# Attention stage buffering: a third count buffer, a 28-slot score ring, the relocated transposed input, and staged clearing of the count table

A Trainium2 kernel in raw Bass, reviewed for correctness before it was run.

## The reference

~~~python
import numpy as np
import jax
import jax.numpy as jnp
def _softmax(x, axis=-1):
    return jax.nn.softmax(x, axis=axis)
def _gelu(x):
    return jax.nn.gelu(x, approximate=True)
def _silu(x):
    return jax.nn.silu(x)
def _sigmoid(x):
    return jax.nn.sigmoid(x)
def _layernorm(x, axis=-1, eps=1e-05):
    m = jnp.mean(x, axis=axis, keepdims=True)
    v = jnp.var(x, axis=axis, keepdims=True)
    return (x - m) / jnp.sqrt(v + eps)
def _scatter_add(tgt, idx, src, axis=0):
    return tgt.at[idx].add(src)
def _segment_sum(src, seg, n):
    return jax.ops.segment_sum(src, seg, n)
kernel_name = 'mk_gnn_resnorm_d2_gnn_r32_d7b6f4'
def setup_inputs(seed: int=0):
    np.random.seed(seed)
    _w = jnp.asarray
    def _rec_inputs():
        import jax
        import jax.numpy as jnp
        _gk = jax.random.key(seed)
        x = -0.0005121 + 1.001 * jax.random.normal(jax.random.fold_in(_gk, 1), (3125, 64), jnp.float32)
        src = jax.random.randint(jax.random.fold_in(_gk, 2), (100000,), 0, 3125, jnp.int32)
        dst = jax.random.randint(jax.random.fold_in(_gk, 3), (100000,), 0, 3125, jnp.int32)
        _o = jnp.argsort(dst, stable=True)
        src = src[_o]
        dst = dst[_o]
        edge_attr_16 = jax.random.uniform(jax.random.fold_in(_gk, 11), (100000, 16), jnp.float32, 0.0, 1)
        return (x, src, dst, edge_attr_16)
    x, src, dst, edge_attr_16 = _rec_inputs()
    def _L0_gnn_setup():
        import jax, jax.numpy as jnp
        import numpy as np
        N_ATOMS = 50000
        N_PAIRS = 25000
        F = 64
        R = 16
        N_RES = 3
        def ssp(x):
            return jax.nn.softplus(x) - jnp.log(2.0).astype(x.dtype)
        key = jax.random.key(seed)
        ks = jax.random.split(key, 16)
        s = 0.1
        return {'atomic_embedding': jax.random.normal(ks[0], (N_ATOMS, F), jnp.float32), 'f_ij': jax.random.uniform(ks[1], (N_PAIRS, R), jnp.float32), 'pair_indices': jax.random.randint(ks[2], (2, N_PAIRS), 0, N_ATOMS, jnp.int32), 'W_att': jax.random.normal(ks[3], (F, R), jnp.float32) * s, 'W_i': jax.random.normal(ks[4], (F, F), jnp.float32) * s, 'b_i': jnp.zeros((F,), jnp.float32), 'W_j': jax.random.normal(ks[5], (F, F), jnp.float32) * s, 'b_j': jnp.zeros((F,), jnp.float32), 'W_v': jax.random.normal(ks[6], (F, F), jnp.float32) * s, 'b_v': jnp.zeros((F,), jnp.float32), 'res_dense_W': jax.random.normal(ks[7], (N_RES, F, F), jnp.float32) * s, 'res_dense_b': jnp.zeros((N_RES, F), jnp.float32), 'res_res_W': jax.random.normal(ks[8], (N_RES, F, F), jnp.float32) * s, 'res_res_b': jnp.zeros((N_RES, F), jnp.float32), 'gate': jnp.ones((F,), jnp.float32)}
    _L0_gnn_all = _L0_gnn_setup()
    _L0_gnn_in = {k: v for k, v in _L0_gnn_all.items() if k in ('W_att', 'W_i', 'b_i', 'W_j', 'b_j', 'W_v', 'b_v', 'res_dense_W', 'res_dense_b', 'res_res_W', 'res_res_b', 'gate')}
    del _L0_gnn_all
    def _L1_gnn_setup():
        import jax, jax.numpy as jnp
        import numpy as np
        N, E, D, H, C = (50000, 25000, 64, 2, 64)
        def _transformer_conv(x, src, dst, wq, bq, wk, bk, wv, bv, ws, bs):
            n = x.shape[0]
            q = (x @ wq + bq).reshape(n, H, C)
            k = (x @ wk + bk).reshape(n, H, C)
            v = (x @ wv + bv).reshape(n, H, C)
            qi = q[dst]
            kj = k[src]
            vj = v[src]
            alpha = jnp.einsum('ehc,ehc->eh', qi, kj) / jnp.sqrt(jnp.asarray(C, x.dtype))
            amax = jax.ops.segment_max(alpha, dst, num_segments=n)
            amax = jnp.where(jnp.isfinite(amax), amax, 0.0)
            ex = jnp.exp(alpha - amax[dst])
            denom = jax.ops.segment_sum(ex, dst, num_segments=n)
            a = ex / (denom[dst] + 1e-16)
            out = jax.ops.segment_sum(a[:, :, None] * vj, dst, num_segments=n)
            out = out.mean(axis=1)
            return out + x @ ws + bs
        key = jax.random.key(seed)
        ks = jax.random.split(key, 20)
        x = jax.random.normal(ks[0], (N, D), dtype=jnp.float32)
        edge_index = jax.random.randint(ks[1], (2, E), 0, N, dtype=jnp.int64)
        s = 1.0 / np.sqrt(D)
        def lin(k, din, dout):
            return jax.random.uniform(k, (din, dout), jnp.float32, -s, s)
        inp = {'x': x, 'edge_index': edge_index}
        i = 2
        for l, din in ((1, D), (2, C)):
            for nm, dout in (('wq', H * C), ('wk', H * C), ('wv', H * C), ('ws', C)):
                inp[f'l{l}_{nm}'] = lin(ks[i], din, dout)
                i += 1
                inp[f"l{l}_{nm.replace('w', 'b')}"] = jnp.zeros((dout,), jnp.float32)
        return inp
    _L1_gnn_all = _L1_gnn_setup()
    _L1_gnn_in = {k: v for k, v in _L1_gnn_all.items() if k in ('l1_wq', 'l1_bq', 'l1_wk', 'l1_bk', 'l1_wv', 'l1_bv', 'l1_ws', 'l1_bs', 'l2_wq', 'l2_bq', 'l2_wk', 'l2_bk', 'l2_wv', 'l2_bv', 'l2_ws', 'l2_bs')}
    del _L1_gnn_all
    return {'x': x, 'src': src, 'dst': dst, 'edge_attr_16': edge_attr_16, 'L0_gnn_W_att': _L0_gnn_in['W_att'], 'L0_gnn_W_i': _L0_gnn_in['W_i'], 'L0_gnn_b_i': _L0_gnn_in['b_i'], 'L0_gnn_W_j': _L0_gnn_in['W_j'], 'L0_gnn_b_j': _L0_gnn_in['b_j'], 'L0_gnn_W_v': _L0_gnn_in['W_v'], 'L0_gnn_b_v': _L0_gnn_in['b_v'], 'L0_gnn_res_dense_W': _L0_gnn_in['res_dense_W'], 'L0_gnn_res_dense_b': _L0_gnn_in['res_dense_b'], 'L0_gnn_res_res_W': _L0_gnn_in['res_res_W'], 'L0_gnn_res_res_b': _L0_gnn_in['res_res_b'], 'L0_gnn_gate': _L0_gnn_in['gate'], 'L1_gnn_l1_wq': _L1_gnn_in['l1_wq'], 'L1_gnn_l1_bq': _L1_gnn_in['l1_bq'], 'L1_gnn_l1_wk': _L1_gnn_in['l1_wk'], 'L1_gnn_l1_bk': _L1_gnn_in['l1_bk'], 'L1_gnn_l1_wv': _L1_gnn_in['l1_wv'], 'L1_gnn_l1_bv': _L1_gnn_in['l1_bv'], 'L1_gnn_l1_ws': _L1_gnn_in['l1_ws'], 'L1_gnn_l1_bs': _L1_gnn_in['l1_bs'], 'L1_gnn_l2_wq': _L1_gnn_in['l2_wq'], 'L1_gnn_l2_bq': _L1_gnn_in['l2_bq'], 'L1_gnn_l2_wk': _L1_gnn_in['l2_wk'], 'L1_gnn_l2_bk': _L1_gnn_in['l2_bk'], 'L1_gnn_l2_wv': _L1_gnn_in['l2_wv'], 'L1_gnn_l2_bv': _L1_gnn_in['l2_bv'], 'L1_gnn_l2_ws': _L1_gnn_in['l2_ws'], 'L1_gnn_l2_bs': _L1_gnn_in['l2_bs']}
def reference(x, src, dst, edge_attr_16, L0_gnn_W_att, L0_gnn_W_i, L0_gnn_b_i, L0_gnn_W_j, L0_gnn_b_j, L0_gnn_W_v, L0_gnn_b_v, L0_gnn_res_dense_W, L0_gnn_res_dense_b, L0_gnn_res_res_W, L0_gnn_res_res_b, L0_gnn_gate, L1_gnn_l1_wq, L1_gnn_l1_bq, L1_gnn_l1_wk, L1_gnn_l1_bk, L1_gnn_l1_wv, L1_gnn_l1_bv, L1_gnn_l1_ws, L1_gnn_l1_bs, L1_gnn_l2_wq, L1_gnn_l2_bq, L1_gnn_l2_wk, L1_gnn_l2_bk, L1_gnn_l2_wv, L1_gnn_l2_bv, L1_gnn_l2_ws, L1_gnn_l2_bs):
    import jax
    import jax.numpy as jnp
    def _L0_gnn_ref(atomic_embedding, f_ij, pair_indices, W_att, W_i, b_i, W_j, b_j, W_v, b_v, res_dense_W, res_dense_b, res_res_W, res_res_b, gate):
        import jax, jax.numpy as jnp
        import numpy as np
        N_ATOMS = 50000
        N_PAIRS = 25000
        F = 64
        R = 16
        N_RES = 3
        def ssp(x):
            return jax.nn.softplus(x) - jnp.log(2.0).astype(x.dtype)
        x = atomic_embedding
        idx_i = pair_indices[0]
        idx_j = pair_indices[1]
        n_atoms = x.shape[0]
        xa = ssp(x)
        g = jnp.einsum('pr,fr->pf', f_ij, W_att)
        x_i = ssp(jnp.einsum('nf,gf->ng', xa, W_i) + b_i)
        x_j = ssp(jnp.einsum('nf,gf->ng', xa, W_j) + b_j)
        msg = x_j[idx_j] * g
        m = x_i + jax.ops.segment_sum(msg, idx_i, num_segments=n_atoms)
        for k in range(res_dense_W.shape[0]):
            h = ssp(jnp.einsum('nf,gf->ng', m, res_dense_W[k]) + res_dense_b[k])
            m = m + jnp.einsum('nf,gf->ng', h, res_res_W[k]) + res_res_b[k]
        m = ssp(m)
        return gate * x + jnp.einsum('nf,gf->ng', m, W_v) + b_v
    def _L1_gnn_ref(x, edge_index, l1_wq, l1_bq, l1_wk, l1_bk, l1_wv, l1_bv, l1_ws, l1_bs, l2_wq, l2_bq, l2_wk, l2_bk, l2_wv, l2_bv, l2_ws, l2_bs):
        import jax, jax.numpy as jnp
        import numpy as np
        N, E, D, H, C = (50000, 25000, 64, 2, 64)
        def _transformer_conv(x, src, dst, wq, bq, wk, bk, wv, bv, ws, bs):
            n = x.shape[0]
            q = (x @ wq + bq).reshape(n, H, C)
            k = (x @ wk + bk).reshape(n, H, C)
            v = (x @ wv + bv).reshape(n, H, C)
            qi = q[dst]
            kj = k[src]
            vj = v[src]
            alpha = jnp.einsum('ehc,ehc->eh', qi, kj) / jnp.sqrt(jnp.asarray(C, x.dtype))
            amax = jax.ops.segment_max(alpha, dst, num_segments=n)
            amax = jnp.where(jnp.isfinite(amax), amax, 0.0)
            ex = jnp.exp(alpha - amax[dst])
            denom = jax.ops.segment_sum(ex, dst, num_segments=n)
            a = ex / (denom[dst] + 1e-16)
            out = jax.ops.segment_sum(a[:, :, None] * vj, dst, num_segments=n)
            out = out.mean(axis=1)
            return out + x @ ws + bs
        src, dst = (edge_index[0], edge_index[1])
        h = _transformer_conv(x, src, dst, l1_wq, l1_bq, l1_wk, l1_bk, l1_wv, l1_bv, l1_ws, l1_bs)
        h = _transformer_conv(h, src, dst, l2_wq, l2_bq, l2_wk, l2_bk, l2_wv, l2_bv, l2_ws, l2_bs)
        return h
    edge_index = jnp.stack([src, dst])
    x = _layernorm(x + _L0_gnn_ref(x, edge_attr_16, edge_index, L0_gnn_W_att, L0_gnn_W_i, L0_gnn_b_i, L0_gnn_W_j, L0_gnn_b_j, L0_gnn_W_v, L0_gnn_b_v, L0_gnn_res_dense_W, L0_gnn_res_dense_b, L0_gnn_res_res_W, L0_gnn_res_res_b, L0_gnn_gate), axis=-1)
    x = _layernorm(x + _L1_gnn_ref(x, edge_index, L1_gnn_l1_wq, L1_gnn_l1_bq, L1_gnn_l1_wk, L1_gnn_l1_bk, L1_gnn_l1_wv, L1_gnn_l1_bv, L1_gnn_l1_ws, L1_gnn_l1_bs, L1_gnn_l2_wq, L1_gnn_l2_bq, L1_gnn_l2_wk, L1_gnn_l2_bk, L1_gnn_l2_wv, L1_gnn_l2_bv, L1_gnn_l2_ws, L1_gnn_l2_bs), axis=-1)
    return x
_drawn_inputs = setup_inputs
def setup_inputs(seed=0):
    import zlib
    import numpy as np
    out = dict(_drawn_inputs(seed))
    spreads = {'L0_gnn_b_i': (0.0, 0.545),
     'L0_gnn_b_j': (0.0, 0.1),
     'L0_gnn_b_v': (0.0, 0.1),
     'L0_gnn_res_dense_b': (0.0, 0.455),
     'L0_gnn_res_res_b': (0.0, 0.1),
     'L0_gnn_gate': (1.0, 0.2),
     'L1_gnn_l1_bq': (0.0, 0.8),
     'L1_gnn_l1_bk': (0.0, 0.8),
     'L1_gnn_l1_bv': (0.0, 0.1),
     'L1_gnn_l1_bs': (0.0, 0.1),
     'L1_gnn_l2_bq': (0.0, 0.8),
     'L1_gnn_l2_bk': (0.0, 0.8),
     'L1_gnn_l2_bv': (0.0, 0.1),
     'L1_gnn_l2_bs': (0.0, 0.1)}
    factors = {'L1_gnn_l1_wq': 3.473, 'L1_gnn_l1_wk': 3.438, 'L1_gnn_l2_wq': 8.0, 'L1_gnn_l2_wk': 8.0}
    for name, (base, spread) in spreads.items():
        noise = np.random.default_rng([zlib.crc32(name.encode()), seed]).standard_normal(out[name].shape)
        drawn = base * np.exp(spread * noise) if base else spread * noise
        out[name] = jnp.asarray(drawn.astype(out[name].dtype))
    for name, factor in factors.items():
        out[name] = (out[name] * factor).astype(out[name].dtype)
    return out
~~~

## The kernel before

This version passed the check below.

Parts that the change does not touch are left out, as marked.

~~~python
from contextlib import ExitStack
import concourse.bass as bass
from concourse import mybir
N = 3125
E = 100000
F = 64
R = 16
P = 125
NT = N // P
G = 8
EP = 128
EJ = -(-E // (EP * 2 * G)) * 2 * G
NG = EJ // G
SHORT = E // EP
LONGS = E - EP * SHORT
TAILG = SHORT // G
assert SHORT + 1 <= EJ and TAILG == NG - 1 and LONGS % 16 == 0
HALF = (NT + 1) // 2
HC = HALF * P
LC = HC // 5
CH = 7
LOADS = 2 * 7 + 2
BLK = 4
MW = 112
D = BLK * MW
ND = CH * D
ON = ND // MW
QN = 5
QUINTS = NT // QN
SLOTS = 30
LEAD = 4
BANKS = 6
EMPTY = 2.0 ** -60
GAP_SCALE = 4.09
GAP_BIAS = -97.2
assert ND >= N and D <= 512 and MW <= P and SLOTS % QN == 0
FILLS = 50
FILL = -(-(N * ND + 2 * EP) // (128 * FILLS))
HI = 5
LO = N // HI
LOW = LO + 7
PIECES = 3
BEHIND = 4
KC = N // 2
KEY0 = KC * (ND + 1)
EARLIER = 4 * EP
SPLIT = P // 16 * 16
BIG = 1e30
FLOOR = -1e20
HEADS = 2
EXP_LN_SET = 6
ATT = CH * NT
def build(nc, x, src, dst, edge_attr, W_att, W_i, b_i, W_j, b_j, W_v, b_v, rd_W, rd_b, rr_W, rr_b, gate,
          wq1, bq1, wk1, bk1, wv1, bv1, ws1, bs1, wq2, bq2, wk2, bk2, wv2, bv2, ws2, bs2, out):
    f32 = mybir.dt.float32
    f16 = mybir.dt.float16
    bf16 = mybir.dt.bfloat16
    i32 = mybir.dt.int32
    ALU = mybir.AluOpType
    ACT = mybir.ActivationFunctionType
    AX = mybir.AxisListType.X
    layers = [(wq1, bq1, wk1, bk1, wv1, bv1, ws1, bs1), (wq2, bq2, wk2, bk2, wv2, bv2, ws2, bs2)]
    xj_dram = nc.dram_tensor("xj_rows", [N, F], f32, kind="Internal").ap()
    cnt_dram = nc.dram_tensor("edge_counts", [128 * FILLS * FILL, 1], f32, kind="Internal").ap()
    cnt_fills = cnt_dram.rearrange("(p a b) o -> p a (b o)", p=128, a=FILLS)
    cnt_rows = cnt_dram[0:N * ND, :].rearrange("(t p d) o -> p t (d o)", p=P, t=NT)
    ctx = ExitStack()
    with ctx:
        ctx.enter_context(nc.allow_non_contiguous_dma(reason="short bias columns"))
        def sb(name, cols, dt=f32):
            return ctx.enter_context(nc.sbuf_tensor(name, [128, cols], dt))
        sems = {}
        def sem(name):
            if name not in sems:
                sems[name] = ctx.enter_context(nc.semaphore(name))
            return sems[name]
        T = sb("scores", SLOTS * HEADS * D)
        XH = sb("nodes_and_gaps", QN * D + ON * F)
        X1t, Ht = XH[:, 0:QN * D], XH[:, QN * D:QN * D + ON * F]
        SKt = sb("dense_weights", 9 * 128)
        hTt = sb("h_features", ND)
        qTt = sb("q_features", ND)
        kTt = sb("k_features", ND)
        Vt = sb("v_nodes", NT * HEADS * F)
        Rt = sb("running_max", HEADS * D)
        MBt = sb("max_of_targets", HEADS * D)
        CL = sb("counts_and_logs", 2 * QN * D)
        WL = sb("layer_weights", 128 + 128 + 128 + 64)
        BR = sb("bias_rows", 2 * 128 + 64)
        BC = sb("bias_columns", 18)
        ident = sb("identity", 128)
        identh = sb("identity16", 128, f16)
        small = sb("small", 224)
        halfc = sb("half_column", 1)
        kh = sb("keys16", 2 * G, f16)
        identk = sb("identity_scaled16", 128, f16)
        PS = ctx.enter_context(nc.psum_tensor("PS", [128, 8, 512], f32))
        def grid(t, a, off=0, b=None, parts=128):
            return t[0:parts, off:off + a * b].rearrange("p (a b) -> p a b", b=b)
        X = CL[0:P, 2000:2000 + (NT + 1) * F].rearrange("p (j h f) -> p j h f", h=2, f=F)
        X1 = X1t[0:P, 0:NT * F].rearrange("p (t f) -> p t f", f=F)
        H = Ht[0:P, 0:NT * F].rearrange("p (t f) -> p t f", f=F)
        BD = grid(SKt, 9, 0, 128)
        BDraw = grid(T, 9, 0, 128)
        xT2 = T[:, 25000:25000 + HC]
        M = kTt[:, 0:HC]
        Z = qTt[:, 0:HC]
        LG = Vt[:, 0:HC]
        XA = hTt[:, 0:HC]
        XJ = T[:, 1200:1200 + HC]
        XJn = grid(T, NT + 1, 3000, F, P)
        cfill = CL[:, 0:FILL]
        at = [5000]
        def take(n):
            at[0] += n
            return at[0] - n
        def taken(n):
            o = take(n)
            return T[:, o:o + n]
        def taken16(n, dt):
            return taken((n + 1) // 2).bitcast(dt)
        gx = [X1t[:, u * G * F:(u + 1) * G * F] for u in range(2)]
        f8 = [taken(G * R), taken(G * R)]
        fT = taken(EP)
        Wblk = taken(G * F)
        low = taken(3 * EP)
# ... lines 127 to 145 left out
        srch_all, dsth_all = taken16(EJ, f16), taken16(EJ, f16)
        assert at[0] <= 25000, at[0]
        srcf_all, dstf_all = cnt_all, trash_all
        sc = [0]
        def col(n):
            sc[0] += n
            assert sc[0] <= 192
            return small[:, sc[0] - n:sc[0]]
        moved, weight, los, keyc = (col(G) for _ in range(4))
        hi_is = col(HI * G).rearrange("p (k s) -> p k s", k=HI)
        hi_k = col(HI * G).rearrange("p (k s) -> p k s", k=HI)
        dcur = [col(G).bitcast(i32) for _ in range(2)]
        cidx = [col(G).bitcast(i32) for _ in range(2)]
        cnt = [col(G) for _ in range(2)]
        trash_i = col(2).bitcast(i32)
        trash = col(2)
        srch, dsth = kh[:, 0:G], kh[:, G:2 * G]
        sums = [PS[0:P, b, 0:HI * F].rearrange("p (h f) -> p h f", h=HI) for b in range(HI)]
        AGG = X
        Ts = T[0:P, :].rearrange("p (s h d) -> p s h d", s=SLOTS, h=HEADS)
        RM, MB = (t[0:P, :].rearrange("p (h d) -> p h d", h=HEADS) for t in (Rt, MBt))
        C5 = [CL[0:P, r * QN * D:(r + 1) * QN * D].rearrange("p (t d) -> p t d", t=QN) for r in range(2)]
        qT, kT = qTt[:, :], kTt[:, :]
        V = Vt[0:P, :].rearrange("p (t h c) -> p t h c", t=NT, h=HEADS)
        mrow = small[0:MW, 192:192 + BLK * HEADS]
        G5 = [XH[0:P, r * QN * D // 2:(r + 1) * QN * D // 2].bitcast(bf16).rearrange("p (t d) -> p t d", t=QN) for r in range(2)]
        DN, AOn = SKt[:, 0:D], SKt[:, D:2 * D]
        rec = DN
        minus = identk
        o = 2 * D
        head_of = SKt[:, o:o + 128]
        halves = SKt[:, o + 128:o + 192]
        ones = SKt[0:P, o + 192:o + 224]
        O = Ht[0:MW, :].rearrange("p (t f) -> p t f", t=ON)
        lnsum, lnvar = T[0:P, 9000:9000 + NT], T[0:P, 9100:9100 + NT]
        lnsq = grid(T, NT, 10000, F, P)
        osum, ovar = T[0:MW, 9000:9000 + ON], T[0:MW, 9100:9100 + ON]
        osq = grid(T, ON, 10000, F, MW)
        def rows_of(l):
            return slice(F * l, F * l + F)
        def wq_(l):
            return WL[rows_of(l), 0:128]
        def wk_(l):
# ... lines 189 to 196 left out
        def by_vector(c, i):
            return c == CH - 1 and i % QN in (1, 3, 4)
        shifts = {}
        for v in range(2):
# ... lines 201 to 211 left out
        AO, DEN = PS[:, 4, 0:D], PS[:, 5, 0:D]
# ... lines 213 to 224 left out
        def load_features(eng, g, u):
            for q, width, rows in edge_parts(edge_attr):
                v = rows.rearrange("(p j) r -> p (j r)", p=q.stop - q.start)
                n = G * R
                if isinstance(g, int) and g == TAILG:
                    n = (width - g * G) * R
                eng.dma_start(f8[u][q, 0:n], v[:, bass.ds(g * (G * R), n)]).then_inc(sem(f"f_loaded{u}"), 16)
        def load_weights(eng, h):
# ... lines 233 to 238 left out
            for i, b in enumerate((b_i, b_j, b_v, gate)):
                eng.dma_start(BC[q, i:i + 1], b.rearrange("(f o) -> f o", o=1)).then_inc(sem("weights_loaded"), 16)
            for i, b in ((4, rd_b), (7, rr_b)):
                eng.dma_start(BC[q, i:i + 3], b.rearrange("k f -> f k")).then_inc(sem("weights_loaded"), 16)
        block = ctx.enter_context(nc.Block())
        @block.sync
        def _(sp):
            xv = x.rearrange("(t p) f -> p t f", p=P)
            for q in (slice(0, SPLIT), slice(SPLIT, P)):
                sp.dma_start(X[q, :, 0, :], xv[q, 0:HALF, :]).then_inc(sem("x_loaded"), 16)
                sp.dma_start(X[q, 0:NT - HALF, 1, :], xv[q, HALF:NT, :]).then_inc(sem("x_loaded"), 16)
            load_weights(sp, 0)
            sp.wait_ge(sem("edges_padded"), 2)
            for a, dest in ((src, src_i), (dst, dst_i)):
                for q, width, keys in edge_parts(a):
                    sp.dma_start(dest[q, 0:width], keys.rearrange("(p j) -> p j", p=q.stop - q.start)
                                 ).then_inc(sem("edges_loaded"), 16)
            sp.dma_start(Watt, W_att).then_inc(sem("watt_loaded"), 16)
            for u in range(2):
                load_features(sp, u, u)
            sp.wait_ge(sem("fills_set"), 1)
            for a in range(FILLS):
                sp.dma_start(cnt_fills[:, a, :], cfill).then_inc(sem("counts_cleared"), 16)
            for l, (wq, bq, wk, bk, wv, bv, ws, bs) in enumerate(layers):
                for w, dest in ((wq, wq_(l)), (wk, wk_(l)), (wv, wv_(l)), (ws, ws_(l))):
                    sp.dma_start(dest, w).then_inc(sem("layer_weights"), 16)
                for b, i in ((bq, 12 + l), (bk, 14 + l)):
                    sp.dma_start(BC[:, i:i + 1], b.rearrange("(f o) -> f o", o=1)).then_inc(sem("layer_weights"), 16)
                sp.dma_start(BR[:, 128 * l:128 * l + 128], bv.rearrange("(o f) -> o f", o=1).to_broadcast([128, 128])).then_inc(sem("layer_weights"), 16)
            sp.dma_start(BC[F:128, 16:17], layers[0][7].rearrange("(f o) -> f o", o=1)).then_inc(sem("layer_weights"), 16)
            sp.dma_start(BR[:, 256:320], layers[1][7].rearrange("(o f) -> o f", o=1).to_broadcast([128, F])).then_inc(sem("layer_weights"), 16)
            sp.wait_ge(sem("count_added"), 16 * EJ)
            def load(k):
                c, g = k // QUINTS % CH, k % QUINTS
                if k >= 2:
                    sp.wait_ge(sem("scored"), QN * (k - 1))
                for q in (slice(0, SPLIT), slice(SPLIT, P)):
                    sp.dma_start(C5[k % 2][q], cnt_rows[q, g * QN:(g + 1) * QN, c * D:(c + 1) * D]).then_inc(sem(f"count_loaded{k % 2}"), 16)
            sp.wait_ge(sem("sum_blocks"), 1)
            for k in range(2 * CH * QUINTS):
                load(k)
            sp.wait_ge(sem("result_ready"), 1)
            full = N // MW
            sp.dma_start(out[0:full * MW, :].rearrange("(t p) f -> p t f", p=MW), O[:, 0:full, :]).then_inc(sem("stored"), 16)
            sp.dma_start(out[full * MW:N, :], O[0:N - full * MW, full, :]).then_inc(sem("stored"), 16)
            sp.wait_ge(sem("stored"), 32)
        @block.gpsimd
        def _(pool):
            nc.gpsimd.memset(BDraw, 0.0).then_inc(sem("bd_zeroed"), 1)
            nc.gpsimd.iota(src_i[:, SHORT:EJ], pattern=[[0, EJ - SHORT]], base=N, channel_multiplier=0).then_inc(sem("edges_padded"), 1)
            nc.gpsimd.memset(T[:, dst_o + SHORT:dst_o + EJ], 0.0).then_inc(sem("edges_padded"), 1)
            nc.gpsimd.memset(ident[:, :], 0.0).then_inc(sem("ident_zeroed"), 1)
            pool.wait_ge(sem("ident_zeroed"), 1)
            nc.gpsimd.affine_select(out=ident[:, :], in_=ident[:, :], compare_op=ALU.not_equal, fill=1.0, base=0,
                                    pattern=[[-1, 128]], channel_multiplier=1).then_inc(sem("ident_ready"), 1)
            nc.gpsimd.memset(Wblk, 0.0).then_inc(sem("wblk_zeroed"), 1)
            nc.gpsimd.memset(cfill, EMPTY).then_inc(sem("fills_set"), 1)
            nc.gpsimd.iota(iota_i, pattern=[[1, LOW]], base=0, channel_multiplier=0).then_inc(sem("iota_set"), 1)
            nc.gpsimd.memset(low, float(EARLIER)).then_inc(sem("low_set"), 1)
            pool.wait_ge(sem("low_set"), 1)
            nc.gpsimd.affine_select(out=low, in_=low, compare_op=ALU.is_gt, fill=1.0, base=EP,
                                    pattern=[[-1, 3 * EP]], channel_multiplier=1).then_inc(sem("low_ready"), 1)
            nc.gpsimd.iota(trash_i, pattern=[[EP, 2]], base=N * ND, channel_multiplier=1).then_inc(sem("trash_iota"), 1)
            def settled():
                pool.sem_inc(sem("pool_waited"), 1)
# ... lines 304 to 307 left out
            def scatter(h, s, index, value):
# ... lines 309 to 311 left out
                pool.indirect_dma_start(cnt_dram, bass.IndirectOffsetOnAxis(ap=index[:, s:s + 1], axis=0),
                                        value[:, s:s + 1], None, compute_op=ALU.add
                                        ).then_inc(sem("count_added"), 16)
            def group(g, u, scatters):
# ... lines 316 to 319 left out
                for s in range(0, G, 2):
# ... lines 321 to 323 left out
                    for e in range(2):
                        gather(g, u, s + e)
            pool.wait_ge(sem("xj_stored"), 32)
            for g in range(BEHIND):
                group(g, g % 2, False)
# ... lines 329 to 344 left out
        def _(act):
# ... lines 346 to 350 left out
            def ssp(z):
# ... lines 352 to 355 left out
                act.wait_ge(sem("ssp_abs"), k + 1)
                nc.scalar.activation(LG, LG, ACT.Exp, scale=-1.0).then_inc(sem("ssp_exp"), 1)
                act.wait_ge(sem("ssp_exp"), k + 1)
                nc.scalar.activation(LG, LG, ACT.Ln, scale=0.5, bias=halfc[:, :]).then_inc(sem("ssp_ln"), 1)
            def lin_bias(b):
                lin_n[0] += 1
                act.wait_ge(sem("lin_done"), lin_n[0])
                act.wait_ge(sem("ssp_done"), ssp_n[0])
                nc.scalar.activation(five(Z), lin5, ACT.Identity, bias=BC[:, b:b + 1]).then_inc(sem("lin_used"), 1)
                act.wait_ge(sem("lin_used"), lin_n[0])
            act.wait_ge(sem("x_blocks"), 1)
            nc.scalar.activation(xT2[:, 0:1500].rearrange("p (a b) -> p a b", a=3), pairs[0], ACT.Copy).then_inc(sem("xT_copied"), 1)
            nc.scalar.activation(xT2[:, 1500:HC].rearrange("p (a b) -> p a b", a=1), pairs[1], ACT.Copy).then_inc(sem("xT_copied"), 1)
            act.wait_ge(sem("xT_copied"), 2)
            act.wait_ge(sem("half_set"), 1)
# ... lines 371 to 385 left out
            for q in (slice(0, SPLIT), slice(SPLIT, P)):
                act.dma_start(xj_dram.rearrange("(t p) f -> p t f", p=P)[q], XJn[q, 0:NT, :]).then_inc(sem("xj_stored"), 16)
            act.wait_ge(sem("wblk_zeroed"), 1)
            act.wait_ge(sem("wattT_copied"), 1)
# ... lines 390 to 417 left out
            for k in range(4):
                for a in range(5):
# ... lines 420 to 426 left out
                    act.wait_ge(sem("block_abs"), n + 1)
                    nc.scalar.activation(cols(LG, a), cols(LG, a), ACT.Exp, scale=-1.0).then_inc(sem("block_exp"), 1)
                    act.wait_ge(sem("block_exp"), n + 1)
                    nc.scalar.activation(cols(LG, a), cols(LG, a), ACT.Ln, scale=0.5, bias=halfc[:, :]).then_inc(sem("block_ln"), 1)
            act.wait_ge(sem("y_in_psum"), 1)
            for h in range(2):
                nc.scalar.activation(H[:, HALF * h:HALF * h + 12, :].rearrange("p (a b) f -> p a b f", a=3),
                                     PS[0:P, 0:3, :].rearrange("p a (b h f) -> p a b h f", h=2, f=F)[:, :, :, h, :],
                                     ACT.Copy).then_inc(sem("y_nodes"), 1)
            nc.scalar.activation(H[:, 12, :], PS[0:P, 3, 0:F], ACT.Copy).then_inc(sem("y_nodes"), 1)
            def ln_act(k, rows, squares, var):
                act.wait_ge(sem("ln_centered"), k + 1)
                nc.scalar.activation(squares, rows, ACT.Square).then_inc(sem("ln_squared"), 1)
                act.wait_ge(sem("ln_var"), k + 1)
                nc.scalar.activation(var, var, ACT.Sqrt).then_inc(sem("ln_std"), 1)
            ln_act(0, H, lnsq, lnvar)
            load_exp_ln()
            for b in range(7):
                n = min(4, NT - 4 * b)
                act.wait_ge(sem("h_block"), b + 1)
                nc.scalar.activation(hTt[0:F, 4 * b * P:(4 * b + n) * P], PS[0:F, b, 0:n * P], ACT.Copy
                                     ).then_inc(sem("hT_copied"), 1)
            def logs(k):
                act.wait_ge(sem(f"count_loaded{k % 2}"), 32 * (k // 2 + 1))
                nc.scalar.activation(C5[k % 2], C5[k % 2], ACT.Ln, scale=2.0).then_inc(sem("logged"), 1)
                act.wait_ge(sem("logged"), k + 1)
                if k >= 2:
                    act.wait_ge(sem("scores_in_psum"), QN * (k - 1))
                nc.scalar.activation(G5[k % 2], C5[k % 2], ACT.Exp, scale=-GAP_SCALE, bias=BC[0:P, 17:18]).then_inc(sem("gaps_ready"), 1)
            act.wait_ge(sem("gap_bias_set"), 1)
            for l in range(2):
                act.wait_ge(sem("bias_scaled"), 1)
                for c in range(CH):
                    act.wait_ge(sem("qk_in_psum"), 2 * (CH * l + c) + 2)
                    nc.scalar.activation(qT[:, c * D:(c + 1) * D], qk_bank(2 * c + 1), ACT.Identity, scale=0.125, bias=BC[:, 12 + l:13 + l]
                                         ).then_inc(sem("q_copied"), 1)
                if l == 0:
                    for k in range(2):
                        logs(k)
                def spread(c):
                    act.wait_ge(sem("max_in_psum"), l * CH + c + 1)
                    nc.scalar.activation(MB, PS[0:P, 6:8, 0:D], ACT.Copy).then_inc(sem("max_spread"), 1)
                def exps(c, i):
                    act.wait_ge(sem("shifted_by_vector" if by_vector(c, i) else "shifted"), shifts[l, c, i])
                    t = Ts[:, (l * ATT + c * NT + i) % SLOTS]
                    nc.scalar.activation(t, t, ACT.Exp).then_inc(sem("weighed"), 1)
                def copy_sums(c):
                    act.wait_ge(sem("weighted_sums"), l * ATT + (c + 1) * NT)
                    nc.scalar.activation(DN, DEN, ACT.Copy).then_inc(sem("sums_out"), 1)
                def next_h(c):
                    act.wait_ge(sem("projected"), l * CH + c + 1)
                    nc.scalar.activation(h_(1, c * D, D), PS[F:128, 4, 0:D], ACT.Identity, bias=BC[F:128, 16:17]).then_inc(sem("attended"), 1)
                for c in range(CH + 1):
                    if c:
                        spread(c - 1)
                    for i in range(NT):
                        if c:
                            exps(c - 1, i)
                        if l == 0 and c >= 2 and i == 0:
                            next_h(c - 2)
                        k = QUINTS * (l * CH + c) + i // QN + 2
                        if c < CH and i % QN == 2 and k < 2 * CH * QUINTS:
                            logs(k)
                    if c:
# ... lines 491 to 495 left out
        def _(dve):
            ssp_n, lin_n = [0], [0]
            def ssp(z, dest):
                ssp_n[0] += 1
                dve.wait_ge(sem("ssp_ln"), ssp_n[0])
                nc.vector.scalar_tensor_tensor(dest, z, 0.0, LG, ALU.max, ALU.add).then_inc(sem("ssp_done"), 1)
            chain = [0]
            def link(ins):
                chain[0] += 1
                ins.then_inc(sem("vector_chain"), 1)
                dve.wait_ge(sem("vector_chain"), chain[0])
            nc.vector.memset(BC[:, 17:18], GAP_BIAS).then_inc(sem("gap_bias_set"), 1)
            nc.vector.memset(halfc[:, :], 0.5).then_inc(sem("half_set"), 1)
            nc.vector.memset(X[:, HALF - 1, 1, :], 0.0).then_inc(sem("pad_zeroed"), 1)
            dve.wait_ge(sem("ident_ready"), 1)
            nc.vector.tensor_copy(identh[:, :], ident[:, :]).then_inc(sem("ident16_ready"), 1)
            nc.vector.tensor_scalar(identk[:, :], ident[:, :], float(ND), None, ALU.mult).then_inc(sem("ident16_ready"), 1)
            for k in range(HI):
                nc.vector.memset(hi_k[:, k, :], float(k)).then_inc(sem("hi_numbers"), 1)
# ... lines 515 to 520 left out
            def prepare_edges():
                dve.wait_ge(sem("edges_loaded"), 64)
                nc.vector.tensor_scalar(srch_all, src_i, float(-KC), None, ALU.add).then_inc(sem("edges_ready"), 1)
                nc.vector.tensor_scalar(dsth_all, dst_i, float(-KC), None, ALU.add).then_inc(sem("edges_ready"), 1)
                nc.vector.tensor_copy(dstf_all, dst_i).then_inc(sem("vector_chain"), 1)
                chain[0] += 1
                link(nc.vector.tensor_copy(srcf_all, src_i))
                nc.vector.scalar_tensor_tensor(key_all, srcf_all, float(ND), dstf_all, ALU.mult, ALU.add).then_inc(sem("vector_chain"), 1)
                chain[0] += 1
                link(nc.vector.tensor_scalar(hi_all, srcf_all, float(LO), None, ALU.is_ge))
                for k in range(2, HI + 1):
                    link(nc.vector.scalar_tensor_tensor(hi_all, srcf_all, float(k * LO), hi_all, ALU.is_ge, ALU.add))
                nc.vector.scalar_tensor_tensor(lo_all, hi_all, float(-LO), srcf_all, ALU.mult, ALU.add).then_inc(sem("edges_ready"), 1)
                for e in range(2):
                    link(nc.vector.tensor_scalar(trash_all[:, e:EJ:2], key_all[:, e:EJ:2], -1.0, trash[:, e:e + 1], ALU.mult, ALU.add))
                nc.vector.tensor_scalar(key_all, key_all, float(-KEY0), None, ALU.add).then_inc(sem("edges_ready"), 1)
                dve.wait_ge(sem("edges_ready"), 4)
            def stage_targets(g, u):
# ... lines 539 to 549 left out
            def dedupe(g):
# ... lines 551 to 562 left out
                dve.wait_ge(sem("moved"), g + 1)
                nc.vector.scalar_tensor_tensor(cidx_all[:, sl], key_all[:, sl], float(KEY0), moved, ALU.add, ALU.add).then_inc(sem("indexed"), 1)
            def match_low(g, s, first):
                if not first:
# ... lines 567 to 634 left out
            nc.vector.tensor_tensor(M[:, 0:1500].rearrange("p (a b) -> p a b", a=3), M[:, 0:1500].rearrange("p (a b) -> p a b", a=3),
                                    pairs[0], ALU.add).then_inc(sem("m_part"), 1)
            nc.vector.tensor_tensor(M[:, 1500:HC], M[:, 1500:HC], PS[:, 3, 0:P], ALU.add).then_inc(sem("m_part"), 1)
            dve.wait_ge(sem("m_part"), 2)
            dve.sem_inc(sem("m_updated"), 1)
            for k in range(3):
# ... lines 641 to 644 left out
                for a in range(5):
                    dve.wait_ge(sem("block_ln"), 5 * k + a + 1)
                    nc.vector.scalar_tensor_tensor(cols(XA, a), cols(Z, a), 0.0, cols(LG, a), ALU.max, ALU.add).then_inc(sem("block_ssp"), 1)
                for a in range(5):
                    dve.wait_ge(sem("product_done"), 10 * k + 5 + a + 1)
                    nc.vector.scalar_tensor_tensor(cols(M, a), product(2 * k + 1, a), BC[:, 7 + k:8 + k], cols(M, a), ALU.add, ALU.add
                                                   ).then_inc(sem("residual_added"), 1)
            for a in range(5):
                dve.wait_ge(sem("block_ln"), 15 + a + 1)
                nc.vector.scalar_tensor_tensor(cols(XA, a), cols(M, a), 0.0, cols(LG, a), ALU.max, ALU.add).then_inc(sem("block_ssp"), 1)
            for a in range(5):
                dve.wait_ge(sem("product_done"), 30 + a + 1)
                nc.vector.scalar_tensor_tensor(cols(Z, a), cols(xT2, a), BC[:, 3:4], product(6, a), ALU.mult, ALU.add
                                               ).then_inc(sem("gated"), 1)
            for a in range(5):
                dve.wait_ge(sem("gated"), a + 1)
                nc.vector.scalar_tensor_tensor(cols(Z, a), cols(Z, a), BC[:, 2:3], cols(xT2, a), ALU.add, ALU.add
                                               ).then_inc(sem("y_ready"), 1)
            def layernorm(k, rows, total, squares, var, dest):
                over = list(rows.shape)
                link(nc.vector.tensor_reduce(total, rows, AX, ALU.add))
                link(nc.vector.tensor_scalar(total, total, 1.0 / F, None, ALU.mult))
                nc.vector.tensor_tensor(rows, rows, total.unsqueeze(2).to_broadcast(over), ALU.subtract).then_inc(sem("ln_centered"), 1)
                dve.wait_ge(sem("ln_squared"), k + 1)
                link(nc.vector.tensor_reduce(var, squares, AX, ALU.add))
                nc.vector.tensor_scalar(var, var, 1.0 / F, 1e-5, ALU.mult, ALU.add).then_inc(sem("ln_var"), 1)
                dve.wait_ge(sem("ln_std"), k + 1)
                link(nc.vector.reciprocal(var, var))
                return nc.vector.tensor_tensor(dest, rows, var.unsqueeze(2).to_broadcast(over), ALU.mult)
            dve.wait_ge(sem("y_nodes"), 3)
            layernorm(0, H, lnsum, lnsq, lnvar, X1).then_inc(sem("h_ready"), 1)
            nc.vector.memset(hTt[0:F, N:ND], 0.0).then_inc(sem("hT_cleared"), 1)
            dve.wait_ge(sem("layer_weights"), 16 * LOADS)
            nc.vector.tensor_scalar(BC[:, 12:14], BC[:, 12:14], 0.125, None, ALU.mult).then_inc(sem("bias_scaled"), 1)
            link(nc.vector.memset(head_of, 0.0))
            for g in range(4):
                nc.vector.memset(head_of[32 * g:32 * g + 1, g % 2 * F:g % 2 * F + F], 1.0).then_inc(sem("patterns_set"), 1)
            for h in range(HEADS):
                q = slice(F * h, F * h + F)
                nc.vector.tensor_scalar(halves[q, :], ident[q, q], 0.5, None, ALU.mult).then_inc(sem("patterns_set"), 1)
            nc.vector.memset(ones, 1.0).then_inc(sem("patterns_set"), 1)
            nc.vector.tensor_scalar(minus[:, :], ident[:, :], -1.0, None, ALU.mult).then_inc(sem("patterns_set"), 1)
            for l in range(2):
                if l:
                    dve.wait_ge(sem("projected"), CH)
                    nc.vector.tensor_copy(WL[0:F, 384:448], ident[0:F, 0:F]).then_inc(sem("skip_set"), 1)
                for c in range(CH):
                    dve.wait_ge(sem("qk_in_psum"), 2 * (CH * l + c) + 1)
                    nc.vector.tensor_scalar(kT[:, c * D:(c + 1) * D], qk_bank(2 * c), BC[:, 14 + l:15 + l], None, ALU.add).then_inc(sem("k_copied"), 1)
                bv = BR[0:P, 128 * l:128 * l + 128]
                for b in range(7):
                    n = min(4, NT - 4 * b)
                    dve.wait_ge(sem("v_in_psum"), 7 * l + b + 1)
                    nc.vector.tensor_tensor(V[:, 4 * b:4 * b + n].rearrange("p t h c -> p t (h c)"),
                                            PS[0:P, 6 + b % 2, 0:n * 128].rearrange("p (t c) -> p t c", t=n),
                                            bv.unsqueeze(1).to_broadcast([P, n, 128]), ALU.add).then_inc(sem("v_copied"), 1)
                def score(c, i):
                    n = l * ATT + c * NT + i
                    k = n // QN
                    dve.wait_ge(sem("logged"), k + 1)
                    if n >= SLOTS:
                        dve.wait_ge(sem("weighted_sums"), n - SLOTS + 1)
                    dve.wait_ge(sem("scores_in_psum"), n + 1)
                    nc.vector.tensor_tensor(Ts[:, n % SLOTS], score_slot[n % 2],
                                            C5[k % 2][:, i % QN].unsqueeze(1).to_broadcast([P, HEADS, D]), ALU.add).then_inc(sem("scored"), 1)
                def running(c, i):
                    n = l * ATT + c * NT + i
                    done = (l * CH + c) * (NT - 1) + i - 1
                    dve.wait_ge(sem("scored"), n + 1)
                    if i > 1:
                        dve.wait_ge(sem("max_run"), done)
                    nc.vector.tensor_tensor(RM, RM if i > 1 else Ts[:, (n - 1) % SLOTS], Ts[:, n % SLOTS], ALU.max).then_inc(sem("max_run"), 1)
                def column_max(c):
                    dve.wait_ge(sem("max_moved"), l * CH + c + 1)
                    nc.vector.tensor_reduce(mrow.rearrange("p (h b) -> p h b", h=HEADS),
                                            PS[0:MW, 6:8, 0:BLK * P].rearrange("p h (b c) -> p h b c", b=BLK), AX, ALU.max
                                            ).then_inc(sem("max_reduced"), 1)
                    dve.wait_ge(sem("max_reduced"), l * CH + c + 1)
                    nc.vector.tensor_scalar(mrow, mrow, FLOOR, None, ALU.max).then_inc(sem("max_ready"), 1)
                def shift(c, i):
                    dve.wait_ge(sem("max_spread"), l * CH + c + 1)
                    t = Ts[:, (l * ATT + c * NT + i) % SLOTS]
                    nc.vector.tensor_tensor(t, t, MB, ALU.subtract).then_inc(sem("shifted_by_vector"), 1)
                def normalize(c):
                    dve.wait_ge(sem("sums_spread"), l * CH + c + 1)
                    link(nc.vector.tensor_scalar(rec, DEN, 1e-16, None, ALU.add))
                    link(nc.vector.reciprocal(rec, rec))
                    nc.vector.tensor_tensor(AOn, AO, rec, ALU.mult).then_inc(sem("normalized"), 1)
                def outputs(c):
                    dve.wait_ge(sem("projected"), l * CH + c + 1)
                    nc.vector.tensor_tensor(O[:, BLK * c:BLK * c + BLK, :], PS[0:MW, 4, 0:BLK * F].rearrange("p (t f) -> p t f", t=BLK),
                                            BR[0:MW, 256:320].unsqueeze(1).to_broadcast([MW, BLK, F]), ALU.add).then_inc(sem("attended"), 1)
                for c in range(CH + 1):
                    for i in range(NT):
                        if c < CH:
                            score(c, i)
                        if c and i == 1:
                            column_max(c - 1)
                        if c >= 2 and i == 2:
                            normalize(c - 2)
                        if c >= 2 and i == LEAD - 1 and l:
                            outputs(c - 2)
                        if c < CH and i >= 2:
                            running(c, i - 1)
                        if c < CH and i == NT - 1:
                            running(c, i)
                        if c and by_vector(c - 1, i):
                            shift(c - 1, i)
                normalize(CH - 1)
# ... lines 754 to 758 left out
        def _(pe):
# ... lines 760 to 852 left out
            for a in range(5):
                pe.wait_ge(sem("block_ssp"), 15 + a + 1)
                nc.tensor.matmul(product(6, a), BD[:, 2, :], cols(XA, a), start=True, stop=True).then_inc(sem("product_done"), 1)
            pe.wait_ge(sem("y_ready"), 5)
            to_nodes(Z, "y_in_psum")
            pe.wait_ge(sem("layer_weights"), 16 * LOADS)
# ... lines 859 to 866 left out
            for l in range(2):
# ... lines 868 to 884 left out
                def scores(c, i):
                    n = l * ATT + c * NT + i
                    if n >= 2:
                        pe.wait_ge(sem("scored"), n - 1)
                    if i % QN == 0:
                        pe.wait_ge(sem("gaps_ready"), n // QN + 1)
                    for h in range(HEADS):
                        nc.tensor.matmul(score_slot[n % 2][:, h, :], minus[0:P, 0:P], G5[n // QN % 2][:, i % QN, :], start=True, stop=False)
# ... lines 893 to 957 left out
_INS = ['x', 'src', 'dst', 'edge_attr_16', 'L0_gnn_W_att', 'L0_gnn_W_i', 'L0_gnn_b_i', 'L0_gnn_W_j', 'L0_gnn_b_j', 'L0_gnn_W_v', 'L0_gnn_b_v', 'L0_gnn_res_dense_W', 'L0_gnn_res_dense_b', 'L0_gnn_res_res_W', 'L0_gnn_res_res_b', 'L0_gnn_gate', 'L1_gnn_l1_wq', 'L1_gnn_l1_bq', 'L1_gnn_l1_wk', 'L1_gnn_l1_bk', 'L1_gnn_l1_wv', 'L1_gnn_l1_bv', 'L1_gnn_l1_ws', 'L1_gnn_l1_bs', 'L1_gnn_l2_wq', 'L1_gnn_l2_bq', 'L1_gnn_l2_wk', 'L1_gnn_l2_bk', 'L1_gnn_l2_wv', 'L1_gnn_l2_bv', 'L1_gnn_l2_ws', 'L1_gnn_l2_bs']
_OUTS = [((3125, 64), 'float32')]
def kernel(**inputs):
# ... lines 961 to 966 left out
    for name in _INS:
        a = _np.ascontiguousarray(inputs[name])
        arrays[f"in_{name}_dram"] = a
        args.append(nc.dram_tensor(f"in_{name}_dram", a.shape, _mybir.dt.from_np(a.dtype), kind="ExternalInput").ap())
    for i, (shape, dtype) in enumerate(_OUTS):
        dt = _mybir.dt.from_np(_np.dtype(dtype))
        args.append(nc.dram_tensor(f"out_{i}_dram", shape, dt, kind="ExternalOutput").ap())
# ... lines 974 to 977 left out
~~~

## The change

The change gives the count tiles a third SBUF buffer, so that the load for group k waits only on the scoring of group k-3 and the count DMA runs further ahead of the Ln and Exp work. To pay for it, the ring of score tiles shrinks from 30 to 28 slots, and the transposed input `xT2` moves from the tail of `T` into the new third of `CL`, with a wait on `y_ready` before that third is first loaded. It also holds back all but eight of the fills that clear the count table until the `xj` rows are stored, so that early DMA traffic competes less with that store.

~~~diff
--- before.py
+++ after.py
@@ -26,16 +26,18 @@
 ND = CH * D
 ON = ND // MW
 QN = 5
 QUINTS = NT // QN
-SLOTS = 30
+SLOTS = 28
+CBUFS = 3
 LEAD = 4
 BANKS = 6
 EMPTY = 2.0 ** -60
 GAP_SCALE = 4.09
 GAP_BIAS = -97.2
-assert ND >= N and D <= 512 and MW <= P and SLOTS % QN == 0
+assert ND >= N and D <= 512 and MW <= P
 FILLS = 50
+EARLY_FILLS = 8
 FILL = -(-(N * ND + 2 * EP) // (128 * FILLS))
 HI = 5
 LO = N // HI
 LOW = LO + 7
@@ -83,9 +85,9 @@
         kTt = sb("k_features", ND)
         Vt = sb("v_nodes", NT * HEADS * F)
         Rt = sb("running_max", HEADS * D)
         MBt = sb("max_of_targets", HEADS * D)
-        CL = sb("counts_and_logs", 2 * QN * D)
+        CL = sb("counts_and_logs", CBUFS * QN * D)
         WL = sb("layer_weights", 128 + 128 + 128 + 64)
         BR = sb("bias_rows", 2 * 128 + 64)
         BC = sb("bias_columns", 18)
         ident = sb("identity", 128)
@@ -101,9 +103,9 @@
         X1 = X1t[0:P, 0:NT * F].rearrange("p (t f) -> p t f", f=F)
         H = Ht[0:P, 0:NT * F].rearrange("p (t f) -> p t f", f=F)
         BD = grid(SKt, 9, 0, 128)
         BDraw = grid(T, 9, 0, 128)
-        xT2 = T[:, 25000:25000 + HC]
+        xT2 = CL[:, 4600:4600 + HC]
         M = kTt[:, 0:HC]
         Z = qTt[:, 0:HC]
         LG = Vt[:, 0:HC]
         XA = hTt[:, 0:HC]
@@ -163,9 +165,9 @@
         sums = [PS[0:P, b, 0:HI * F].rearrange("p (h f) -> p h f", h=HI) for b in range(HI)]
         AGG = X
         Ts = T[0:P, :].rearrange("p (s h d) -> p s h d", s=SLOTS, h=HEADS)
         RM, MB = (t[0:P, :].rearrange("p (h d) -> p h d", h=HEADS) for t in (Rt, MBt))
-        C5 = [CL[0:P, r * QN * D:(r + 1) * QN * D].rearrange("p (t d) -> p t d", t=QN) for r in range(2)]
+        C5 = [CL[0:P, r * QN * D:(r + 1) * QN * D].rearrange("p (t d) -> p t d", t=QN) for r in range(CBUFS)]
         qT, kT = qTt[:, :], kTt[:, :]
         V = Vt[0:P, :].rearrange("p (t h c) -> p t h c", t=NT, h=HEADS)
         mrow = small[0:MW, 192:192 + BLK * HEADS]
         G5 = [XH[0:P, r * QN * D // 2:(r + 1) * QN * D // 2].bitcast(bf16).rearrange("p (t d) -> p t d", t=QN) for r in range(2)]
@@ -257,8 +259,10 @@
             for u in range(2):
                 load_features(sp, u, u)
             sp.wait_ge(sem("fills_set"), 1)
             for a in range(FILLS):
+                if a == EARLY_FILLS:
+                    sp.wait_ge(sem("xj_stored"), 32)
                 sp.dma_start(cnt_fills[:, a, :], cfill).then_inc(sem("counts_cleared"), 16)
             for l, (wq, bq, wk, bk, wv, bv, ws, bs) in enumerate(layers):
                 for w, dest in ((wq, wq_(l)), (wk, wk_(l)), (wv, wv_(l)), (ws, ws_(l))):
                     sp.dma_start(dest, w).then_inc(sem("layer_weights"), 16)
@@ -269,12 +273,14 @@
             sp.dma_start(BR[:, 256:320], layers[1][7].rearrange("(o f) -> o f", o=1).to_broadcast([128, F])).then_inc(sem("layer_weights"), 16)
             sp.wait_ge(sem("count_added"), 16 * EJ)
             def load(k):
                 c, g = k // QUINTS % CH, k % QUINTS
-                if k >= 2:
-                    sp.wait_ge(sem("scored"), QN * (k - 1))
+                if k == CBUFS - 1:
+                    sp.wait_ge(sem("y_ready"), 5)
+                if k >= CBUFS:
+                    sp.wait_ge(sem("scored"), QN * (k - CBUFS + 1))
                 for q in (slice(0, SPLIT), slice(SPLIT, P)):
-                    sp.dma_start(C5[k % 2][q], cnt_rows[q, g * QN:(g + 1) * QN, c * D:(c + 1) * D]).then_inc(sem(f"count_loaded{k % 2}"), 16)
+                    sp.dma_start(C5[k % CBUFS][q], cnt_rows[q, g * QN:(g + 1) * QN, c * D:(c + 1) * D]).then_inc(sem(f"count_loaded{k % CBUFS}"), 16)
             sp.wait_ge(sem("sum_blocks"), 1)
             for k in range(2 * CH * QUINTS):
                 load(k)
             sp.wait_ge(sem("result_ready"), 1)
@@ -446,14 +452,14 @@
                 act.wait_ge(sem("h_block"), b + 1)
                 nc.scalar.activation(hTt[0:F, 4 * b * P:(4 * b + n) * P], PS[0:F, b, 0:n * P], ACT.Copy
                                      ).then_inc(sem("hT_copied"), 1)
             def logs(k):
-                act.wait_ge(sem(f"count_loaded{k % 2}"), 32 * (k // 2 + 1))
-                nc.scalar.activation(C5[k % 2], C5[k % 2], ACT.Ln, scale=2.0).then_inc(sem("logged"), 1)
+                act.wait_ge(sem(f"count_loaded{k % CBUFS}"), 32 * (k // CBUFS + 1))
+                nc.scalar.activation(C5[k % CBUFS], C5[k % CBUFS], ACT.Ln, scale=2.0).then_inc(sem("logged"), 1)
                 act.wait_ge(sem("logged"), k + 1)
                 if k >= 2:
                     act.wait_ge(sem("scores_in_psum"), QN * (k - 1))
-                nc.scalar.activation(G5[k % 2], C5[k % 2], ACT.Exp, scale=-GAP_SCALE, bias=BC[0:P, 17:18]).then_inc(sem("gaps_ready"), 1)
+                nc.scalar.activation(G5[k % 2], C5[k % CBUFS], ACT.Exp, scale=-GAP_SCALE, bias=BC[0:P, 17:18]).then_inc(sem("gaps_ready"), 1)
             act.wait_ge(sem("gap_bias_set"), 1)
             for l in range(2):
                 act.wait_ge(sem("bias_scaled"), 1)
                 for c in range(CH):
@@ -705,9 +711,9 @@
                     if n >= SLOTS:
                         dve.wait_ge(sem("weighted_sums"), n - SLOTS + 1)
                     dve.wait_ge(sem("scores_in_psum"), n + 1)
                     nc.vector.tensor_tensor(Ts[:, n % SLOTS], score_slot[n % 2],
-                                            C5[k % 2][:, i % QN].unsqueeze(1).to_broadcast([P, HEADS, D]), ALU.add).then_inc(sem("scored"), 1)
+                                            C5[k % CBUFS][:, i % QN].unsqueeze(1).to_broadcast([P, HEADS, D]), ALU.add).then_inc(sem("scored"), 1)
                 def running(c, i):
                     n = l * ATT + c * NT + i
                     done = (l * CH + c) * (NT - 1) + i - 1
                     dve.wait_ge(sem("scored"), n + 1)
~~~

## The check

The check is the build for the chip, then a run in the instruction-level simulator with its race detector on. The run must end, and the outputs must be finite and agree with the reference within bounds. The ways it can end:

A. it passes
B. a data race: two accesses to the same memory (SBUF, PSUM or DRAM) that nothing orders, a PSUM bank conflict among them
C. a semaphore race: a wait that different increments can meet, or an increment or clear that is not ordered with a wait and can change what the wait sees
D. deadlock or hang: instructions wait on each other for ever, whether the build finds the cycle, the simulator stops, or the run times out
E. NaN or inf turns up in an output or on the way
F. wrong values: finite, but they differ from the reference by more than the check allows
G. a read of memory that was never written or still holds another tile's data, or an access out of bounds
H. the build refuses the kernel: no space, an operand or instruction that the hardware rules do not allow, or a check of the builder such as low-precision accumulation
I. the chip stops the program with an error

## The review, before the run

**Ring of score tiles, `SLOTS` 30 to 28 (highest risk).** `score(c, i)` has n = 175l + 25c + i and runs `dve.wait_ge(sem("weighted_sums"), n - SLOTS + 1)`. `copy_sums` waits for `l * ATT + (c + 1) * NT`, so `weighted_sums` rises by 25 per chunk.

With 30 slots, tile (c, i) needed the weighted sum of (c-1, i-5). With 28 it needs (c-1, i-3). So `score(c, 3)` now waits for 175l + 25(c-1) + 1, which is the first weighted sum of chunk c-1. Before, that first appeared at `score(c, 5)`.

That first sum opens a new accumulation in the single pair `AO, DEN = PS[:, 4, 0:D], PS[:, 5, 0:D]`. In layer 1, bank 4 also holds the projection of chunk c-2. VectorE empties it in `outputs(c - 2)`, which reads `PS[0:MW, 4, 0:BLK * F]` and raises `attended`. TensorE cannot restart bank 4 before that read. The PE code is not shown, but the earlier version passed the race detector, so some wait must enforce this order.

VectorE is in order, and its loop body runs `score(c, i)` first. Only later in the same trip does it reach `if c >= 2 and i == LEAD - 1 and l: outputs(c - 2)`, with `LEAD` still 4, so i = 3. Take l = 1, c = 2, i = 3:
- n = 228, and the wait is `weighted_sums` >= 201.
- Reaching 201 needs tile (1, 0) of layer 1, which writes bank 4.
- That write needs `outputs(0)` to have read bank 4.
- `outputs(0)` sits behind the blocked `score(2, 3)` on VectorE.

This is a closed cycle. With 30 slots the same trip waited for 199, a sum of chunk 0, and `outputs(0)` ran before `score(2, 5)`.

Layer 0 escapes this particular cycle, because ScalarE drains bank 4 in `next_h(c - 2)`. That needs `normalize(c - 2)`, which VectorE reaches at i = 2, ahead of `score(c, 3)`.

**Third count buffer.** `load(k)` for k >= 3 waits for `scored` >= 5(k-2), so every tile of group k-3 has been read. `logs(k)` waits 32(k//3+1) on `count_loaded{k % 3}`, against two DMAs of 16 per load. The next load on the same semaphore follows the scoring of the earlier group, so no two loads share it in flight. `G5` stays at two buffers, guarded by `scores_in_psum`. Safe.

**`xT2` in `CL`.** It occupies 4600..6225, inside the third buffer 4480..6720. It is clear of `cfill` (0..1532) and `X` (2000..3664). Its last readers are the five `gated` and `y_ready` instructions, and `load(2)` waits for `y_ready` 5. Safe.

**`T` at 25088 columns.** The scratch assertion `at[0] <= 25000` still holds it. The visible uses of `Ts` take one slot at a time, so dropping `SLOTS % QN == 0` does no harm there.

**SBUF space.** The visible tensors sum to about 52,667 words, or 210,668 bytes per partition. The Trainium skill's SBUF page gives roughly 208 KiB usable, which is 212,992 bytes. It fits narrowly.

**Staged fills.** SP waits for `xj_stored` 32 after eight fills. The first x, edge and weight loads it issues all come before that wait. Layer weights come after it but are first needed later. No cycle is visible.

**Numerics.** Values and the order of arithmetic are unchanged.

Least trust: the `weighted_sums` wait in `score`, set against the place of `outputs` in the same VectorE loop.

Chances: A 6%, B 3%, C 1%, D 86%, E 0.5%, F 1%, G 1%, H 1%, I 0.5%.

Forecast: D.

## The result

The version deadlocked.

~~~text
DeadlockException: Deadlock detected!
simulate(): machine quiescent with 59 timeline(s) still parked — deadlock:
  core 0 I-1000: parked on DeviceAcquire { device: Engine { engine: Pool, component: WAIT_STAGE }, role: OTHER, parts: DeviceParts { mask: 65535, mode: 0 } }
  core 0 I-1001: parked on DeviceAcquire { device: Engine { engine: Pool, component: WAIT_STAGE }, role: OTHER, parts: DeviceParts { mask: 65535, mode: 0 } }
  core 0 I-1002: parked on DeviceAcquire { device: Engine { engine: Pool, component: WAIT_STAGE }, role: OTHER, parts: DeviceParts { mask: 65535, mode: 0 } }
  core 0 I-1003: parked on DeviceAcquire { device: Engine { engine: Pool, component: WAIT_STAGE }, role: OTHER, parts: DeviceParts { mask: 65535, mode: 0 } }
  core 0 I-1004: parked on DeviceAcquire { device: Engine { engine: Pool, component: WAIT_STAGE }, role: OTHER, parts: DeviceParts { mask: 65535, mode: 0 } }
  core 0 I-1005: parked on DeviceAcquire { device: Engine { engine: Pool, component: ISSUE_QUEUE }, role: OTHER, parts: DeviceParts { mask: 65535, mode: 0 } }
  core 0 I-10169: parked on DeviceAcquire { device: Engine { engine: PE, component: WAIT_STAGE }, role: OTHER, parts: DeviceParts { mask: 65535, mode: 0 } }
  core 0 I-10169: parked on SemWait { wait: SyncWait { sync_type: semaphore, id: 184, ant_name: Some("attended"), wait_mode: sem_ge_imm, wait_value: Some(8), wait_reg: None }, receive_overhead_ns: 29 }
  core 0 I-10170: parked on DeviceAcquire { device: Engine { engine: PE, component: WAIT_STAGE }, role: OTHER, parts: DeviceParts { mask: 65535, mode: 0 } }
  core 0 I-10172: parked on DeviceAcquire { device: Engine { engine: PE, component: WAIT_STAGE }, role: OTHER, parts: DeviceParts { mask: 65535, mode: 0 } }
  core 0 I-10173: parked on DeviceAcquire { device: Engine { engine: PE, component: WAIT_STAGE }, role: OTHER, parts: DeviceParts { mask: 65535, mode: 0 } }
  core 0 I-10174: parked on DeviceAcquire { device: Engine { engine: PE, component: WAIT_STAGE }, role: OTHER, parts: DeviceParts { mask: 65535, mode: 0 } }
  core 0 I-10175: parked on DeviceAcquire { device: Engine { engine: PE, component: WAIT_STAGE }, role: OTHER, parts: DeviceParts { mask: 65535, mode: 0 } }
  core 0 I-10177: parked on DeviceAcquire { device: Engine { engine: PE, component: WAIT_STAGE }, role: OTHER, parts: DeviceParts { mask: 65535, mode: 0 } }
  core 0 I-10178: parked on DeviceAcquire { device: Engine { engine: PE, component: WAIT_STAGE }, role: OTHER, parts: DeviceParts { mask: 65535, mode: 0 } }
[cut]
~~~

## The repair

A later version passed the same check. Against the failing version:

~~~diff
--- before.py
+++ after.py
@@ -736,26 +736,26 @@
                     link(nc.vector.tensor_scalar(rec, DEN, 1e-16, None, ALU.add))
                     link(nc.vector.reciprocal(rec, rec))
                     nc.vector.tensor_tensor(AOn, AO, rec, ALU.mult).then_inc(sem("normalized"), 1)
                 def outputs(c):
                     dve.wait_ge(sem("projected"), l * CH + c + 1)
                     nc.vector.tensor_tensor(O[:, BLK * c:BLK * c + BLK, :], PS[0:MW, 4, 0:BLK * F].rearrange("p (t f) -> p t f", t=BLK),
                                             BR[0:MW, 256:320].unsqueeze(1).to_broadcast([MW, BLK, F]), ALU.add).then_inc(sem("attended"), 1)
                 for c in range(CH + 1):
                     for i in range(NT):
+                        if c >= 2 and i == LEAD - 1 and l:
+                            outputs(c - 2)
                         if c < CH:
                             score(c, i)
                         if c and i == 1:
                             column_max(c - 1)
                         if c >= 2 and i == 2:
                             normalize(c - 2)
-                        if c >= 2 and i == LEAD - 1 and l:
-                            outputs(c - 2)
                         if c < CH and i >= 2:
                             running(c, i - 1)
                         if c < CH and i == NT - 1:
                             running(c, i)
                         if c and by_vector(c - 1, i):
                             shift(c - 1, i)
                 normalize(CH - 1)
                 if l:
                     outputs(CH - 1)
~~~

## Which parts matter

Each of these was run through the same check:

- only the part of the repair at lines 745 to 745 (from `if c < CH:`) of the failing version: failed with a data race ("PsumBankConflict: PSUM bank conflict (core 0): PE WRITE(PS) and the earlier DVE READ(PS) both use PSUM bank 4, partitions 0-31, and nothing orders them: the earlier instruction is DVE instruction #7507 and engine PE is only synchronized with DVE instructions through #7506. Two engines may not access one 2048-byte PSUM bank within the same 32-partition quadrant at the same time, reads included and whether or not their bytes overlap (here partitions 0-111 on DVE and 0-63 on PE): the bank is one single-ported RAM per partition and the hardware does not arbi")
- only the part of the repair at lines 751 to 752 (from `if c >= 2 and i == LEAD - 1 and l:`) of the failing version: deadlocked, as before

## Why

The fault lies in `SLOTS = 28` combined with the place of `outputs(c - 2)` in the VectorE loop. Neither hangs without the other: the version before had the same loop order with 30 slots and passed, and the repaired version has 28 slots with the lines moved and passed.

`score(c, i)` may overwrite its ring slot only after `dve.wait_ge(sem("weighted_sums"), n - SLOTS + 1)`, where n = 175l + 25c + i. Take l = 1, c = 2, i = 3, so n = 228.
- With 30 slots the wait is for 199, a tile of chunk 0 of that layer.
- With 28 slots the wait is for 201 = 175 + 25 + 1, the first weighted sum of chunk 1.

With 30 slots the wait for 201 first came at `score(2, 5)`, after `outputs(0)` in trip i = 3.

**Who holds what, in code order.** In the failing version's trip c = 2, i = 3, VectorE reaches `score(c, i)` first. The lines `if c >= 2 and i == LEAD - 1 and l:` and `outputs(c - 2)` come later in the same trip. So `outputs(0)` stands behind the wait for 201.

The tool shows TensorE parked on `ant_name: Some("attended")` with `wait_value: Some(8)`. Layer 0 raises `attended` once per chunk in `next_h`, seven times over the layer (the printed loop shows chunks 0 to 5; the call for chunk 6 must be in the lines left out). Increment 8 is therefore the first one of layer 1, which is `outputs(0)`. That read empties bank 4, `PS[0:MW, 4, 0:BLK * F]`, and `AO` is in the same bank. TensorE waits for it before it writes bank 4 again, so weighted sum 201 never comes. VectorE waits for TensorE and TensorE waits for VectorE.

Earlier trips of layer 1 escape. At c = 1, i = 3 the wait is for 176, the first sum of chunk 0, and no `outputs` of layer 1 is due before it.

**The repair.** It moves the two `outputs` lines ahead of `score`. `outputs(0)` then waits only for `projected`. The visible work on VectorE that leads to it, `normalize(0)`, is done in trip i = 2. `attended` reaches 8 before VectorE blocks on 201. No wait is weakened and `SLOTS` stays 28, so this cures the cycle rather than hiding it.

**The part runs.** The two halves are one move.
- Inserting the early call alone leaves two calls per chunk. The check then reports a bank 4 conflict between a TensorE write and a VectorE read on partitions 0-111. That is the `0:MW` read of `outputs`, with MW = 112. The early call's increment already lets TensorE write bank 4 again, and the late call then reads that bank with nothing to order TensorE's next writes after that read. The doubled increments also put `attended` ahead of the reads of later chunks. The message does not say which call it names; the late one is the likelier.
- Deleting the late call alone leaves no `outputs` for chunks 0 to 5 in the loop. TensorE waits for an increment that comes only after the loop, and the run deadlocks again.

`CBUFS`, the move of `xT2`, the `y_ready` wait and `EARLY_FILLS` are all still there in the passing version, and none of them enters this cycle, so they are not the cause.

**What is not settled.** The list is cut, and it shows no VectorE entry. The TensorE code around bank 4 is left out. The VectorE side of the cycle rests on the arithmetic above and on the repair. By the same count, 29 slots would place the wait for 201 at i = 4, after `outputs`, and so avoid the cycle (not run).

## On a chip

It would very likely hang on a chip too: both waits are real semaphore waits, and neither increment can be issued. This rests on the code's wait order and on the Trainium skill's page on debugging hangs, which names unsatisfiable semaphore waits as a cause of kernel hangs; no chip run is shown.

## The review in hindsight

The review forecast the deadlock and found this cycle, with the same trip: l = 1, c = 2, i = 3, waiting for 201.

The deciding step was to turn the ring size into a reach across chunks, from i-5 to i-3. It then asked which VectorE line in that very trip frees what the awaited sum needs. Comparing the position of `score(c, i)` with that of `outputs(c - 2)` inside one loop body closed the argument.

The TensorE wait on `attended` was not visible. The review inferred it from the shared bank 4 and from the earlier version having passed the race detector. The message's `wait_value: Some(8)` later confirmed that inference.

The clearing of layer 0 agrees with the result: the value 8 lies just past layer 0's seven increments. The review's other clearances also stood, since the third count buffer, `xT2` and the staged fills are unchanged in the version that passed. No real flaw shows in it.

## What to carry to other kernels

When a ring of buffers shrinks, recompute for every trip which event the reuse wait now needs, and look hardest where it crosses into the next chunk's accumulation. Then check whether the waiting engine itself must still do something, later in its own program order, before that event can happen, such as emptying a PSUM bank. If so, change the order or the ring size, or let another engine do that work. When the work is moved ahead of the wait, check what the moved work itself waits for, and move it rather than copy it: here a second copy read the bank again after TensorE had been released, raised the semaphore twice per chunk, and the check reported a PSUM bank conflict in place of the deadlock.
